# Final join of the two expert-total tables: the loads, the add, its semaphores and its waiters

A Trainium2 kernel in raw Bass, reviewed for correctness before it was run.

## The reference

~~~python
import numpy as np
import jax
import jax.numpy as jnp
def _softmax(x, axis=-1):
    return jax.nn.softmax(x, axis=axis)
def _gelu(x):
    return jax.nn.gelu(x, approximate=True)
def _silu(x):
    return jax.nn.silu(x)
def _sigmoid(x):
    return jax.nn.sigmoid(x)
def _layernorm(x, axis=-1, eps=1e-05):
    m = jnp.mean(x, axis=axis, keepdims=True)
    v = jnp.var(x, axis=axis, keepdims=True)
    return (x - m) / jnp.sqrt(v + eps)
def _scatter_add(tgt, idx, src, axis=0):
    return tgt.at[idx].add(src)
def _segment_sum(src, seg, n):
    return jax.ops.segment_sum(src, seg, n)
kernel_name = 'mk_decoder_postln_d1_seqx_r4_87b41d'
def setup_inputs(seed: int=0):
    np.random.seed(seed)
    _w = jnp.asarray
    def _rec_inputs():
        import jax
        import jax.numpy as jnp
        _rk = jax.random.key(seed)
        x = 7.22e-05 + 1 * jax.random.normal(jax.random.fold_in(_rk, 1), (32, 128, 256), jnp.float32)
        _lenS = 128 - jax.random.randint(jax.random.fold_in(_rk, 7), (32,), 0, max(1, 128 // 4) + 1, jnp.int32)
        _lenS2 = 128 - jax.random.randint(jax.random.fold_in(_rk, 8), (32,), 0, max(1, 128 // 4) + 1, jnp.int32)
        _ctx_1024P = jax.random.normal(jax.random.fold_in(_rk, 11), (32, 16, 256), jnp.float32)
        _ctx_1024c = jax.random.dirichlet(jax.random.fold_in(_rk, 511), 0.3 * jnp.ones((16,), jnp.float32), (32, 128))
        _ctx_1024t = jnp.einsum('bsk,bkd->bsd', _ctx_1024c, _ctx_1024P)
        _ctx_1024t = _ctx_1024t * jax.lax.rsqrt(jnp.mean(jnp.square(_ctx_1024t)) + 1e-12) * 0.953939
        ctx_1024 = 4.13588e-05 + 0.999923 * (_ctx_1024t + 0.3 * jax.random.normal(jax.random.fold_in(_rk, 611), (32, 128, 256), jnp.float32))
        return (x, ctx_1024)
    x, ctx_1024 = _rec_inputs()
    def _L0_attn_setup():
        import jax, jax.numpy as jnp
        import numpy as np
        NUM_HEADS = 16
        USE_MASKING = True
        NEG_INF = -1000000000.0
        key = jax.random.key(seed)
        k1, k2 = jax.random.split(key)
        B, S, D = (2, 512, 256)
        x = jax.random.normal(k1, (B, S, D), dtype=jnp.float32)
        qkv_weights = jax.random.normal(k2, (D, 3 * D), dtype=jnp.float32) * (1.0 / np.sqrt(D))
        return {'x': x, 'qkv_weights': qkv_weights}
    _L0_attn_all = _L0_attn_setup()
    _L0_attn_in = {k: v for k, v in _L0_attn_all.items() if k in ('qkv_weights',)}
    del _L0_attn_all
    def _L0_xattn_setup():
        import jax, jax.numpy as jnp
        import numpy as np
        EMBED_DIM = 256
        HEAD_DIM = 256
        GAMMA = 0.96875
        THETA = 10000.0
        SCALE_BASE = 512.0
        def _dup_interleave(x):
            return jnp.repeat(x, 2, axis=-1)
        def _rotate_half(x):
            x_even = x[..., ::2]
            x_odd = x[..., 1::2]
            return jnp.stack((-x_odd, x_even), axis=-1).reshape(x.shape)
        def _xpos(x, offset=0, inverse_scale=False):
            l = x.shape[-2]
            half = HEAD_DIM // 2
            scale_vec = (jnp.arange(0, HEAD_DIM, 2, dtype=jnp.float32) + 0.4 * HEAD_DIM) / (1.4 * HEAD_DIM)
            pos = jnp.arange(offset, offset + l, dtype=jnp.float32)
            scale = scale_vec[None, :] ** (pos / SCALE_BASE)[:, None]
            freqs = 1.0 / THETA ** (jnp.arange(half, dtype=jnp.float32) / half)
            sin_in = pos[:, None] * freqs[None, :]
            sin, cos = (jnp.sin(sin_in), jnp.cos(sin_in))
            if inverse_scale:
                scale = 1.0 / scale
            return x * _dup_interleave(cos * scale) + _rotate_half(x) * _dup_interleave(sin * scale)
        def _decay_mask(l, gamma):
            idx = jnp.arange(l, dtype=jnp.float32)
            diff = idx[:, None] - idx[None, :]
            return jnp.where(diff >= 0, gamma ** diff, 0.0)
        key = jax.random.key(seed)
        k1, k2, k3, k4, k5, k6 = jax.random.split(key, 6)
        B, L = (4, 512)
        s = 1.0 / np.sqrt(EMBED_DIM)
        return {'q': jax.random.normal(k1, (B, L, EMBED_DIM), dtype=jnp.float32), 'k': jax.random.normal(k2, (B, L, EMBED_DIM), dtype=jnp.float32), 'v': jax.random.normal(k3, (B, L, EMBED_DIM), dtype=jnp.float32), 'Wq': jax.random.normal(k4, (EMBED_DIM, HEAD_DIM), dtype=jnp.float32) * s, 'Wk': jax.random.normal(k5, (EMBED_DIM, HEAD_DIM), dtype=jnp.float32) * s, 'Wv': jax.random.normal(k6, (EMBED_DIM, HEAD_DIM), dtype=jnp.float32) * s}
    _L0_xattn_all = _L0_xattn_setup()
    _L0_xattn_in = {k: v for k, v in _L0_xattn_all.items() if k in ('Wq', 'Wk', 'Wv')}
    del _L0_xattn_all
    def _L0_ffn_setup():
        import jax, jax.numpy as jnp
        import numpy as np
        D_MODEL = 256
        FFN = 256
        N_EXPERTS = 8
        N_SHARED = 1
        TOP_K = 2
        B, S = (2, 512)
        def _swiglu(h):
            a, b = jnp.split(h, 2, axis=-1)
            return jax.nn.silu(a) * b
        key = jax.random.key(seed)
        ks = jax.random.split(key, 12)
        sc = 0.02
        return {'x': jax.random.normal(ks[0], (B, S, D_MODEL), dtype=jnp.float32), 'gate_w': jax.random.normal(ks[1], (D_MODEL, N_EXPERTS), dtype=jnp.float32) * sc, 'gate_b': jnp.zeros((N_EXPERTS,), dtype=jnp.float32), 'sw1': jax.random.normal(ks[2], (N_SHARED, D_MODEL, 2 * FFN), dtype=jnp.float32) * sc, 'sb1': jnp.zeros((N_SHARED, 2 * FFN), dtype=jnp.float32), 'sw2': jax.random.normal(ks[3], (N_SHARED, FFN, D_MODEL), dtype=jnp.float32) * sc, 'sb2': jnp.zeros((N_SHARED, D_MODEL), dtype=jnp.float32), 'rw1': jax.random.normal(ks[4], (N_EXPERTS, D_MODEL, 2 * FFN), dtype=jnp.float32) * sc, 'rb1': jnp.zeros((N_EXPERTS, 2 * FFN), dtype=jnp.float32), 'rw2': jax.random.normal(ks[5], (N_EXPERTS, FFN, D_MODEL), dtype=jnp.float32) * sc, 'rb2': jnp.zeros((N_EXPERTS, D_MODEL), dtype=jnp.float32)}
    _L0_ffn_all = _L0_ffn_setup()
    _L0_ffn_in = {k: v for k, v in _L0_ffn_all.items() if k in ('gate_w', 'gate_b', 'sw1', 'sb1', 'sw2', 'sb2', 'rw1', 'rb1', 'rw2', 'rb2')}
    del _L0_ffn_all
    return {'x': x, 'ctx_1024': ctx_1024, 'L0_attn_qkv_weights': _L0_attn_in['qkv_weights'], 'L0_xattn_Wq': _L0_xattn_in['Wq'], 'L0_xattn_Wk': _L0_xattn_in['Wk'], 'L0_xattn_Wv': _L0_xattn_in['Wv'], 'L0_ffn_gate_w': _L0_ffn_in['gate_w'], 'L0_ffn_gate_b': _L0_ffn_in['gate_b'], 'L0_ffn_sw1': _L0_ffn_in['sw1'], 'L0_ffn_sb1': _L0_ffn_in['sb1'], 'L0_ffn_sw2': _L0_ffn_in['sw2'], 'L0_ffn_sb2': _L0_ffn_in['sb2'], 'L0_ffn_rw1': _L0_ffn_in['rw1'], 'L0_ffn_rb1': _L0_ffn_in['rb1'], 'L0_ffn_rw2': _L0_ffn_in['rw2'], 'L0_ffn_rb2': _L0_ffn_in['rb2']}
def reference(x, ctx_1024, L0_attn_qkv_weights, L0_xattn_Wq, L0_xattn_Wk, L0_xattn_Wv, L0_ffn_gate_w, L0_ffn_gate_b, L0_ffn_sw1, L0_ffn_sb1, L0_ffn_sw2, L0_ffn_sb2, L0_ffn_rw1, L0_ffn_rb1, L0_ffn_rw2, L0_ffn_rb2):
    import jax
    import jax.numpy as jnp
    def _L0_attn_ref(x, qkv_weights):
        import jax, jax.numpy as jnp
        import numpy as np
        NUM_HEADS = 16
        USE_MASKING = True
        NEG_INF = -1000000000.0
        B, S, D = x.shape
        H = NUM_HEADS
        Dh = D // H
        qkv = jnp.einsum('bsd,de->bse', x, qkv_weights)
        qkv = qkv.reshape(-1, 3 * D)
        pre_q = qkv[:, 0 * D:1 * D].reshape(-1, S, H, Dh)
        pre_k = qkv[:, 1 * D:2 * D].reshape(-1, S, H, Dh)
        pre_v = qkv[:, 2 * D:3 * D].reshape(-1, S, H, Dh)
        q = jnp.transpose(pre_q, (0, 2, 1, 3)).reshape(-1, S, Dh)
        v = jnp.transpose(pre_v, (0, 2, 1, 3)).reshape(-1, S, Dh)
        k = jnp.transpose(pre_k, (0, 2, 3, 1)).reshape(-1, S, Dh)
        scale = jnp.asarray(np.sqrt(Dh), dtype=x.dtype)
        a = jnp.einsum('aib,ajb->aij', q, k) / scale
        if USE_MASKING:
            tril = jnp.tril(jnp.ones((S, S), dtype=x.dtype))[None]
            a = tril * a + NEG_INF * (1.0 - tril)
        a = jax.nn.softmax(a, axis=-1)
        heads = jnp.einsum('aij,ajb->aib', a, v)
        heads = heads.reshape(-1, H, S, Dh)
        heads = jnp.transpose(heads, (0, 2, 1, 3)).reshape(-1, S, D)
        return heads
    def _L0_xattn_ref(q, k, v, Wq, Wk, Wv):
        import jax, jax.numpy as jnp
        import numpy as np
        EMBED_DIM = 256
        HEAD_DIM = 256
        GAMMA = 0.96875
        THETA = 10000.0
        SCALE_BASE = 512.0
        def _dup_interleave(x):
            return jnp.repeat(x, 2, axis=-1)
        def _rotate_half(x):
            x_even = x[..., ::2]
            x_odd = x[..., 1::2]
            return jnp.stack((-x_odd, x_even), axis=-1).reshape(x.shape)
        def _xpos(x, offset=0, inverse_scale=False):
            l = x.shape[-2]
            half = HEAD_DIM // 2
            scale_vec = (jnp.arange(0, HEAD_DIM, 2, dtype=jnp.float32) + 0.4 * HEAD_DIM) / (1.4 * HEAD_DIM)
            pos = jnp.arange(offset, offset + l, dtype=jnp.float32)
            scale = scale_vec[None, :] ** (pos / SCALE_BASE)[:, None]
            freqs = 1.0 / THETA ** (jnp.arange(half, dtype=jnp.float32) / half)
            sin_in = pos[:, None] * freqs[None, :]
            sin, cos = (jnp.sin(sin_in), jnp.cos(sin_in))
            if inverse_scale:
                scale = 1.0 / scale
            return x * _dup_interleave(cos * scale) + _rotate_half(x) * _dup_interleave(sin * scale)
        def _decay_mask(l, gamma):
            idx = jnp.arange(l, dtype=jnp.float32)
            diff = idx[:, None] - idx[None, :]
            return jnp.where(diff >= 0, gamma ** diff, 0.0)
        qh = _xpos(q @ Wq, offset=0, inverse_scale=False)
        kh = _xpos(k @ Wk, offset=0, inverse_scale=True)
        vh = v @ Wv
        L = qh.shape[-2]
        mask = _decay_mask(L, GAMMA)
        scores = jnp.einsum('bld,bmd->blm', qh, kh) * mask[None, :, :]
        return scores @ vh
    def _L0_ffn_ref(x, gate_w, gate_b, sw1, sb1, sw2, sb2, rw1, rb1, rw2, rb2):
        import jax, jax.numpy as jnp
        import numpy as np
        D_MODEL = 256
        FFN = 256
        N_EXPERTS = 8
        N_SHARED = 1
        TOP_K = 2
        B, S = (2, 512)
        def _swiglu(h):
            a, b = jnp.split(h, 2, axis=-1)
            return jax.nn.silu(a) * b
        hs = jnp.einsum('bsd,ndf->nbsf', x, sw1) + sb1[:, None, None, :]
        shared_out = jnp.einsum('nbsf,nfd->bsd', _swiglu(hs), sw2) + sb2.sum(0)
        probs = jax.nn.softmax(x @ gate_w + gate_b, axis=-1)
        topk_probs, topk_idx = jax.lax.top_k(probs, TOP_K)
        cw = jnp.sum(jax.nn.one_hot(topk_idx, N_EXPERTS, dtype=x.dtype) * topk_probs[..., None], axis=2)
        hr = jnp.einsum('bsd,edf->ebsf', x, rw1) + rb1[:, None, None, :]
        out_e = jnp.einsum('ebsf,efd->ebsd', _swiglu(hr), rw2) + rb2[:, None, None, :]
        routed_out = jnp.einsum('ebsd,bse->bsd', out_e, cw)
        return shared_out + routed_out
    x = _layernorm(x + _L0_attn_ref(x, L0_attn_qkv_weights), axis=-1)
    x = _layernorm(x + _L0_xattn_ref(x, ctx_1024, ctx_1024, L0_xattn_Wq, L0_xattn_Wk, L0_xattn_Wv), axis=-1)
    x = _layernorm(x + _L0_ffn_ref(x, L0_ffn_gate_w, L0_ffn_gate_b, L0_ffn_sw1, L0_ffn_sb1, L0_ffn_sw2, L0_ffn_sb2, L0_ffn_rw1, L0_ffn_rb1, L0_ffn_rw2, L0_ffn_rb2), axis=-1)
    return x
_drawn_inputs = setup_inputs
def setup_inputs(seed=0):
    import zlib
    import numpy as np
    out = dict(_drawn_inputs(seed))
    spreads = {'L0_ffn_gate_b': (0.0, 0.561),
     'L0_ffn_sb1': (0.0, 0.8),
     'L0_ffn_sb2': (0.0, 0.352),
     'L0_ffn_rb1': (0.0, 0.8),
     'L0_ffn_rb2': (0.0, 0.99)}
    factors = {'L0_ffn_sw1': 3.098, 'L0_ffn_sw2': 3.075, 'L0_ffn_rw1': 8.0, 'L0_ffn_rw2': 8.0}
    for name, (base, spread) in spreads.items():
        noise = np.random.default_rng([zlib.crc32(name.encode()), seed]).standard_normal(out[name].shape)
        drawn = base * np.exp(spread * noise) if base else spread * noise
        out[name] = jnp.asarray(drawn.astype(out[name].dtype))
    for name, factor in factors.items():
        out[name] = (out[name] * factor).astype(out[name].dtype)
    return out
~~~

## The kernel before

This version passed the check below.

Parts that the change does not touch are left out, as marked.

~~~python
from contextlib import ExitStack
import numpy as np
import concourse.bass as bass
from concourse import mybir
F32 = mybir.dt.float32
BF16 = mybir.dt.bfloat16
U32 = mybir.dt.uint32
I32 = mybir.dt.int32
ALU = mybir.AluOpType
ACT = mybir.ActivationFunctionType
AX_X = mybir.AxisListType.X
P = 128
B, S, D = 32, 128, 256
DC = D // P
H, DH = 16, 16
NU = S // DH
GB = P // DH
NG = B // GB
NE, TOPK, FFN = 8, 2, 256
VW = 32
CG = P // VW
BANK = 512
REGION = B * S + P
TILES = B * S * TOPK // P + NE - 1
IDLE_ROW = NE * REGION
IDLE = TILES - B * S * TOPK // P
XROWS = IDLE_ROW + IDLE * P
PACKET = D + 5
SLOTS = 12
GROUPS = [(lo, 4) for lo in range(0, B - 4, 4)] + [(B - 4, 2), (B - 2, 2)]
MAX_ORDER = (1, 0, 3, 2)
ROWS = B * S
QB = 4
NQ = B // QB
EARLY = 4
EPS = 1e-5
NEG_INF = -1000000000.0
GAMMA, THETA, SCALE_BASE = 0.96875, 10000.0, 512.0
assert S == P and GB * DH == P and H * DH == D
def shape_tables():
# ... lines 41 to 55 left out
    f32 = np.concatenate([ident, decay, rot_cos, rot_sin,
                          np.tile(np.arange(NE), (P, 1)), np.tile(np.arange(NE) * REGION, (P, 1)),
                          i[:, None], np.tile((np.arange(NE)[None, :] <= np.arange(NE)[:, None]).reshape(-1), (P, 1)),
                          np.tile(np.arange(TILES), (P, 1)), np.tile(np.arange(TILES) * P, (P, 1)),
# ... lines 60 to 73 left out
def decoder_kernel(nc, x, ctx_turned, wqkv, xwq, xwk, xwv, gate_w, gate_b, sw1, sb1, sw2, sb2,
                   rw1, biases, rw2, table_f32, table_bf16, x_turned, x_blocks, out):
    ctx = ExitStack()
    with ctx:
        def sb(name, shape, dt=F32):
            return ctx.enter_context(nc.sbuf_tensor(name, shape, dt))
        def sem(name):
            return ctx.enter_context(nc.semaphore(name))
        k_dram = nc.dram_tensor("k_dram", (B, DH, GB, 2 * DH * NU), F32).ap()
        totals = [nc.dram_tensor(f"total{r}", (ROWS + P, D), F32).ap() for r in range(2)]
        x2T_dram = nc.dram_tensor("x2T_dram", (B, P, DC, P), F32).ap()
        sent = nc.dram_tensor("sent", (XROWS, PACKET), F32).ap()
        ps = ctx.enter_context(nc.psum_tensor("ps", [P, 8, BANK], F32))
        SCORE = [ps[:, u, :] for u in range(4)]
        PROBT = ps[:, 4, :]
        HEADS_T = ps[:, 5, :].rearrange("p (x t) -> p x t", t=P)
        HEADS = ps[:, 5, :].rearrange("p (h v) -> p h v", v=VW)
        QV = ps[:, 6, :]
        Q_TURNED = ps[:, 6, 0:D].rearrange("p (r t) -> p r t", t=P)
        SCX = ps[:, 7, 0:P]
        YX = ps[:, 6, 0:D]
        K_TURNED = ps[:, 7, 0:D].rearrange("p (r t) -> p r t", t=P)
        XV = ps[:, 7, D:2 * D]
        TR = ps[:, 7, 0:D]
        GATE = ps[:, 7, D:D + NE]
        PREFIX = ps[:, 7, D + NE:D + 5 * NE].rearrange("p (b e) -> p b e", e=NE)
        TOTAL = ps[:, 7, D + 5 * NE:D + 6 * NE]
# ... lines 101 to 122 left out
        BH, BY = NE * 2 * FFN, NE * D
# ... lines 124 to 141 left out
        SIDE = 2 * FFN // P + D
# ... lines 143 to 148 left out
        sb2_sb = sb("sb2_sb", [P, D])
        first_use = sb("first_use", [P, 6 * GB * D])
        def part(n, *dims):
            names = "abcd"[:len(dims)]
            return first_use[:, n * GB * D:(n + 1) * GB * D].rearrange(
                f"p ({' '.join(names)}) -> p {' '.join(names)}", **dict(zip(names, dims)))
        RW1 = NE * DC * 2 * FFN
        rw1_sb = first_use[:, 0:RW1]
        rw2_sb = first_use[:, RW1:RW1 + NE * FFN // P * D]
        assert RW1 + NE * FFN // P * D <= 6 * GB * D
        pT = sb("pT", [P, 4, 4, P])
# ... lines 160 to 183 left out
        rstd2 = sb("rstd2", [P, 2, 1])
        packets = sb("packets", [P, SLOTS, PACKET])
        neg_half = sb("neg_half", [P, QB])
        x2T = sb("x2T", [P, 2, DC, P])
# ... lines 188 to 199 left out
        base = sb("base", [P, NE])
        place = sb("place", [P, 2, 4, NE])
        mine = sb("mine", [P, 2, 4, TOPK, NE])
        pos = sb("pos", [P, B, TOPK], U32)
        zeros = sb("zeros", [P, PACKET])
        tail_rows = sb("tail_rows", [P, NE], U32)
        counts = sb("counts", [P, 4, NE])
        counts_i = sb("counts_i", [P, 2, NE], I32)
        upto = sb("upto", [P, NE, NE])
        passed = sb("passed", [P, TILES, NE])
        skipped = sb("skipped", [1, TILES, NE])
        tile_f = sb("tile_f", [P, 2, TILES])
        tile_e = sb("tile_e", [P, TILES])
        tile_expert = sb("tile_expert", [1, TILES], I32)
        tile_row = sb("tile_row", [1, TILES], I32)
        xg = sb("xg", [P, 4, PACKET])
        weight_part = sb("weight_part", [P, 4])
        weight = sb("weight", [P, 4])
        result_row = sb("result_row", [P, 4], U32)
        xgT = sb("xgT", [P, 2, DC, P])
        sil = attn_only[:, 2 * DC * 2 * FFN:2 * DC * 2 * FFN + 2 * FFN].rearrange("p (r f t) -> p r f t", r=2, f=FFN // P)
        ghT = sb("ghT", [P, 2, FFN // P, P])
        yg = sb("yg", [P, 2, D])
        yw = rot[:, :, :, :].rearrange("p r m t -> p (r m t)").rearrange("p (s d) -> p s d", d=D)
        x2T4 = prob[:, :, :, :].rearrange("p r h t -> p (r h t)").rearrange("p (q b c t) -> p q b c t", q=EARLY, b=QB, c=DC)
        ssil = pT[:, :, :, :].rearrange("p u n t -> p (u n t)").rearrange("p (q f t) -> p q f t", q=2, f=FFN // P)
        sgh = sb("sgh", [P, 2, FFN // P, QB * P])
        fin = first_use[:, 0:B * D].rearrange("p (b d) -> p b d", d=D)
        def odd_of(q):
            lo = q % 4 * QB * D
            return (first_use[:, B * D + lo:B * D + lo + QB * D] if q < 4 else attn_only[:, lo:lo + QB * D]
                    ).rearrange("p (b d) -> p b d", d=D)
        bn3 = sb("bn3", [P, NQ, QB, 6])
        mv3 = sb("mv3", [P, NQ, QB, 2])
        var3 = sb("var3", [P, NQ, QB])
        rstd3 = sb("rstd3", [P, NQ, QB])
        shift3 = sb("shift3", [P, NQ, QB])
        ident_in = sem("ident_in")
        tables_in = sem("tables_in")
        w_in = sem("w_in")
        xw_in = sem("xw_in")
        consts_set = sem("consts_set")
        first_in = [sem(f"first_in{j}") for j in range(4)]
        xTu_in = [sem(f"xTu_in{g}") for g in range(NG)]
        wk_in = sem("wk_in")
        cT_in = [sem("cT_in0"), sem("cT_in1")]
        k_made = sem("k_made")
        kk_set = sem("kk_set")
        k_stored = [sem("k_stored_first"), sem("k_stored_rest")]
        xT_in = [sem("xT_in0"), sem("xT_in1")]
        xn_in = [sem("xn_in0"), sem("xn_in1")]
        kp_in = [sem("kp_in0"), sem("kp_in1")]
        qv_made = sem("qv_made")
        q_set = sem("q_set")
        v_set = sem("v_set")
        scored = sem("scored")
# ... lines 256 to 302 left out
        lmax_set = sem("lmax_set")
        gexp_set = sem("gexp_set")
        ginv_set = sem("ginv_set")
        gprob_set = sem("gprob_set")
        top_p_set = sem("top_p_set")
        top_i_set = sem("top_i_set")
        top_f_set = sem("top_f_set")
        pick_set = sem("pick_set")
        picks_set = sem("picks_set")
        place_set = sem("place_set")
        zeros_set = sem("zeros_set")
        part_set = sem("part_set")
        weight_set = sem("weight_set")
        packet_row = sem("packet_row")
        mine_set = sem("mine_set")
        pos_set = sem("pos_set")
        sent_in = [sem(f"sent_in{i}") for i in range(SLOTS)]
        zeros_sent = sem("zeros_sent")
        zeros_put = sem("zeros_put")
        zeros_laid = sem("zeros_laid")
        idle_sent = sem("idle_sent")
        plan_step = sem("plan_step")
        xg_in = [sem(f"xg_in{i}") for i in range(4)]
        row_added = [sem("row_added_even"), sem("row_added_odd")]
        joined = sem("joined")
        xg_turned = sem("xg_turned")
        xgT_set = sem("xgT_set")
        hid_made = sem("hid_made")
        sil_set = sem("sil_set")
        gh_set = sem("gh_set")
        w_first_set = sem("w_first_set")
        w_second_set = sem("w_second_set")
        yg_made = sem("yg_made")
        yg_set = sem("yg_set")
        yw_set = sem("yw_set")
        x2T4_in = [sem(f"x2T4_in{i}") for i in range(EARLY)]
        kept_stored = sem("kept_stored")
        fin_in = [sem(f"fin_in{q}") for q in range(NQ)]
        shid_made = sem("shid_made")
        ssil_set = sem("ssil_set")
        sgh_set = sem("sgh_set")
        sy_made = sem("sy_made")
        sy_added = sem("sy_added")
        bn3_set = sem("bn3_set")
        mv3_set = sem("mv3_set")
        rstd3_set = sem("rstd3_set")
        shift3_set = sem("shift3_set")
        y3_set = sem("y3_set")
        PLAN_STEPS = 15
        TAILS_POOL, TAILS_SP = NE // 4, NE // 4 + 3 * NE // 8
        out_stored = sem("out_stored")
        block = ctx.enter_context(nc.Block())
        FIRST_STEP, END_STEP = -2, group_step(len(GROUPS) - 1) + 5
        def live(t):
            return 0 <= t < B
        def expd_count(t, u):
            return 4 * t + MAX_ORDER.index(u) + 1
        def after(eng, what, count):
            if not isinstance(count, int) or count > 0:
                eng.wait_ge(what, count)
        def kk_of(g):
            return first_use[:, g * GB * D:(g + 1) * GB * D]
        @block.sync
        def _(eng):
# ... lines 367 to 395 left out
            def step(n):
# ... lines 397 to 401 left out
                if live(t):
# ... lines 403 to 407 left out
                    for j in range(GB):
                        lo = 16 * j
                        eng.dma_start(kp[lo:lo + DH, t % 2, j % 2, :, :].rearrange("p a u -> p (a u)"),
                                      k_dram[t, :, j, :]).then_inc(kp_in[t % 2], 16)
# ... lines 412 to 447 left out
                if live(t):
                    if t >= EARLY * QB:
                        eng.wait_ge(x2b_set, t + 1)
                        eng.dma_start(totals[0][t * S:(t + 1) * S, :], x2b[:, t % 2, :]).then_inc(x2_stored[t % 2], 16)
                    eng.wait_ge(x2T_set, t + 1)
                    eng.dma_start(x2T_dram[t], x2T[:, t % 2, :, :]).then_inc(x2T_stored[t % 2], 16)
# ... lines 454 to 468 left out
            def store_kept(q):
                eng.wait_ge(sy_added, 2 * q + 2)
                eng.dma_start(totals[0][q * QB * S:(q + 1) * QB * S, :].rearrange("(b p) d -> p b d", p=P),
                              kept[:, q * QB:(q + 1) * QB, :]).then_inc(kept_stored, 16)
            for q in range(EARLY - 2):
                store_kept(q)
            eng.wait_ge(plan_step, PLAN_STEPS)
            for slot in range(SLOTS):
                eng.wait_ge(sent_in[slot], 32 * len(range(slot, B, SLOTS)))
            eng.wait_ge(zeros_sent, 16 * TAILS_POOL)
            eng.wait_ge(zeros_put, 16 * (TAILS_SP - TAILS_POOL))
# ... lines 480 to 483 left out
                after(eng, yg_set, i - 3)
                after(eng, packet_row, i - 3)
                after(eng, weight_set, i - 3)
                row = eng.value_load(tile_row[0:1, bass.ds(i, 1)], min_val=0, max_val=XROWS - P)
                eng.dma_start(xg[:, slot, :], sent[bass.ds(row, P), :]).then_inc(xg_in[slot], 16)
                e = eng.value_load(tile_expert[0:1, bass.ds(i, 1)], min_val=0, max_val=NE - 1)
                eng.dma_start(side[:, slot, :], biases[bass.ds(e * P, P), :]).then_inc(side_in[slot], 16)
            for i in range(3):
                load(i, i)
            for q in range(EARLY - 2, EARLY):
                store_kept(q)
            load(3, 3)
            for i in range(4, 8):
                load(i, i % 4)
                eng.wait_ge(shid_made, 2 * (i - 4) + 2)
                load_turned(EARLY + i - 4)
            with eng.Fori(2, TILES // 4) as k:
                for n in range(4):
                    load(4 * k + n, n)
            for i in range(TILES // 4 * 4, TILES):
                load(i, i % 4)
            for r in range(2):
                eng.wait_ge(row_added[r], 16 * ((TILES + 1 - r) // 2))
            for q in range(NQ):
                for half, place in enumerate((fin[:, q * QB:(q + 1) * QB, :], odd_of(q))):
                    eng.dma_start(place, totals[half][q * QB * S:(q + 1) * QB * S, :].rearrange("(b p) d -> p b d", p=P)
                                  ).then_inc(fin_in[q], 16)
            for q in range(NQ):
                eng.wait_ge(y3_set, (q + 1) * QB)
                eng.dma_start(out[q * QB:(q + 1) * QB].rearrange("b p d -> p b d"), fin[:, q * QB:(q + 1) * QB, :]
                              ).then_inc(out_stored, 16)
            eng.wait_ge(out_stored, 16 * NQ)
        @block.gpsimd
        def _(eng):
            eng.memset(neg_half[:, :], -0.5)
            eng.memset(zeros[:, :], 0.0)
            eng.memset(gate_b_sb[:, NE:3 * NE], 0.0)
            eng.memset(va[:, :, :, :], 0.0).then_inc(consts_set, 1)
            eng.wait_ge(consts_set, 1)
            eng.memset(va[:, :, :, DH:DH + 1], 1.0)
            eng.memset(kp[:, :, :, :, :], 0.0).then_inc(consts_set, 1)
            eng.wait_ge(consts_set, 2)
            def turn_into(t, m, made, done):
                eng.wait_ge(made, 2 * t + 2)
                after(eng, scx_made, t - 1)
                for e in range(2):
                    eng.tensor_tensor(rot[:, t % 2, m + e, :], ra[:, t % 2, m + e, :], rb[:, t % 2, m + 1 - e, :],
                                      ALU.add).then_inc(done, 1)
            def step(n):
                if n == 2:
                    eng.wait_ge(zeros_set, 1)
                    eng.dma_start(sent[IDLE_ROW:XROWS, :].rearrange("(n p) d -> p n d", p=P),
                                  zeros[:, :].unsqueeze(1).broadcast_to([P, IDLE, PACKET])).then_inc(idle_sent, 16)
                    eng.dma_start(totals[0][ROWS:ROWS + P, :], zeros[:, 0:D]).then_inc(idle_sent, 16)
                if n == 8:
                    eng.dma_start(totals[1][:, :].rearrange("(n p) d -> p n d", p=P),
                                  zeros[:, 0:D].unsqueeze(1).broadcast_to([P, B + 1, D])).then_inc(idle_sent, 16)
                t = n - 5
                if live(t):
# ... lines 543 to 545 left out
                    after(eng, x2_stored[t % 2], (t - EARLY * QB) // 2 * 16)
                    eng.tensor_tensor(kept[:, t, :] if t < EARLY * QB else x2b[:, t % 2, :], packets[:, t % SLOTS, 0:D],
                                      sb2_sb[:, :], ALU.add).then_inc(x2b_set, 1)
                for t in sent_at(n):
                    eng.wait_ge(pos_set, group_of(t) + 1)
                    eng.wait_ge(scored, 4 * min(n + 1, B))
                    for j in range(TOPK):
                        eng.indirect_dma_start(sent, bass.IndirectOffsetOnAxis(ap=pos[:, t, j:j + 1], axis=0),
                                               packets[:, t % SLOTS, :], None).then_inc(sent_in[t % SLOTS], 16)
                t = n - 3
                if live(t):
# ... lines 557 to 572 left out
            def tile_weight(i, slot):
                eng.wait_ge(part_set, i + 1)
                eng.tensor_tensor(weight[:, slot:slot + 1], weight_part[:, slot:slot + 1], xg[:, slot, D + 3:D + 4],
                                  ALU.add).then_inc(weight_set, 1)
            def wait_rows(i, r, added):
                eng.wait_ge(yw_set, i + 1)
                eng.wait_ge(packet_row, i + 1)
                after(eng, row_added[r], 16 * added)
            def add_rows(slot):
                eng.indirect_dma_start(totals[slot % 2], bass.IndirectOffsetOnAxis(ap=result_row[:, slot:slot + 1], axis=0),
                                       yw[:, slot, :], None, compute_op=ALU.add).then_inc(row_added[slot % 2], 16)
            for i in range(2):
                tile_weight(i, i)
            for r in range(2):
                eng.wait_ge(x2_stored[r], 16 * (B - EARLY * QB) // 2)
            eng.wait_ge(idle_sent, 48)
            eng.wait_ge(kept_stored, 16 * EARLY)
            def tiles(k, many=4):
                for n in range(many):
                    i = 4 * k + n
                    wait_rows(i, n % 2, 2 * k + n // 2)
                    tile_weight(i + 2, (n + 2) % 4)
                    add_rows(n)
            tiles(0)
            with eng.Fori(1, TILES // 4) as k:
                tiles(k)
            assert TILES % 4 == 3
            tiles(TILES // 4, 1)
            for i in range(TILES - 2, TILES):
                wait_rows(i, i % 2, i // 2)
                add_rows(i % 4)
            def root(q):
                eng.wait_ge(mv3_set, (q + 1) * (QB + 1))
                eng.tensor_tensor(rstd3[:, q, :], var3[:, q, :], neg_half[:, :], ALU.pow).then_inc(rstd3_set, 1)
            def join(q):
                eng.wait_ge(fin_in[q], 32)
                rows = fin[:, q * QB:(q + 1) * QB, :]
                eng.tensor_tensor(rows, rows, odd_of(q), ALU.add).then_inc(joined, 1)
            join(0)
            join(1)
            root(0)
            join(2)
            root(1)
            join(3)
            root(2)
            join(4)
            join(5)
            root(3)
            join(6)
            root(4)
            join(7)
            root(5)
            root(6)
            root(7)
        @block.tensor
        def _(eng):
            def project_k(g, j, bank):
                for i in range(2):
                    for c in range(DC):
                        mm = eng.matmul(ps[:, bank, i * D:(i + 1) * D].rearrange("p (g c d) -> p g c d", c=2, d=DH),
                                        xTu[g][:, 2 * j + i, c, :, :].rearrange("p b i -> p (b i)"),
                                        wqkv_sb[:, c, D:2 * D].rearrange("p (c g d) -> p g c d", c=2, d=DH),
                                        start=(c == 0), stop=(c == DC - 1))
                mm.then_inc(k_made, 1)
            for g in range(NG - 1):
                eng.wait_ge(xTu_in[g] if g else wk_in, 16)
                for j in range(4):
                    if g == 0:
                        eng.wait_ge(first_in[j], 16)
                    else:
                        eng.wait_ge(kk_set, (g - 1) * 4 + j + 1)
                    project_k(g, j, 4 + j)
# ... lines 645 to 693 left out
            def weigh(t):
# ... lines 695 to 701 left out
                mm.then_inc(heads_made, 1)
            def shared_half(q, f, half, bank):
                if f == 0 and half == 0:
                    eng.wait_ge(x2T4_in[q % EARLY], q // EARLY * 16 + 16)
# ... lines 706 to 877 left out
            shared_output(3, 4)
            eng.wait_ge(base_set, len(GROUPS) + 1)
            eng.wait_ge(res2_set, B)
            eng.wait_ge(sgh_set, 2 * EARLY)
            eng.wait_ge(sy_added, 2 * EARLY)
            eng.wait_ge(plan_step, PLAN_STEPS)
            XGT = ps[:, 7, 0:D]
# ... lines 885 to 1117 left out
        def _(eng):
# ... lines 1119 to 1144 left out
            def add_eps(t, mv, mv_set):
                eng.wait_ge(mv_set, 2 * t + 1)
                eng.tensor_scalar(mv[:, t % 2, 1:2], mv[:, t % 2, 1:2], EPS, None, ALU.add).then_inc(mv_set, 1)
            def largest_logit(q):
                size = GROUPS[q][1]
# ... lines 1150 to 1156 left out
            def sum_gates(q):
                size = GROUPS[q][1]
                eng.wait_ge(gexp_set, q + 1)
                eng.tensor_reduce(gsum[:, q % 2, 0:size], gexp[:, q % 2, 0:size, :], AX_X, ALU.add).then_inc(gsum_set, 1)
            def invert_gates(q):
                size = GROUPS[q][1]
# ... lines 1163 to 1169 left out
            def top_probs(q):
                lo, size = GROUPS[q]
                eng.wait_ge(gprob_set, q + 1)
                for j in range(size):
                    eng.max(top_p[:, lo + j, :], gprob[:, q % 2, j, :]).then_inc(top_p_set, 1)
            def top_experts(q):
                lo, size = GROUPS[q]
                for j in range(size):
                    eng.wait_ge(top_p_set, lo + j + 1)
                    eng.max_index(top_i[:, q % 2, j, :], top_p[:, lo + j, :], gprob[:, q % 2, j, :]).then_inc(top_i_set, 1)
            def end_packets(q):
                lo, size = GROUPS[q]
                slot = lo % SLOTS
                eng.wait_ge(top_i_set, lo + size)
                eng.tensor_copy(packets[:, slot:slot + size, D + 1:D + 3], top_i[:, q % 2, 0:size, 0:TOPK]).then_inc(top_f_set, 1)
                eng.tensor_copy(packets[:, slot:slot + size, D + 3], top_p[:, lo:lo + size, 0])
                eng.tensor_tensor(packets[:, slot:slot + size, D + 4], top_p[:, lo:lo + size, 1], top_p[:, lo:lo + size, 0],
                                  ALU.subtract)
                eng.tensor_copy(packets[:, slot:slot + size, D], result_rows[:, lo:lo + size])
            def pick_experts(q):
                lo, size = GROUPS[q]
                slot = lo % SLOTS
                eng.wait_ge(top_f_set, q + 1)
                eng.tensor_tensor(pick[:, q % 2, 0:size, :, :],
# ... lines 1194 to 1196 left out
            def count_picks(q):
                size = GROUPS[q][1]
                eng.wait_ge(pick_set, q + 1)
                eng.tensor_tensor(picks[:, q % 2, 0:size, :], pick[:, q % 2, 0:size, 0, :], pick[:, q % 2, 0:size, 1, :],
                                  ALU.add).then_inc(picks_set, 1)
            def places(q):
                size = GROUPS[q][1]
                eng.wait_ge(prefix_made, q + 1)
                eng.wait_ge(base_set, q + 1)
                eng.wait_ge(x1T_set, min(group_step(q) + 2, B))
                eng.tensor_tensor(place[:, q % 2, 0:size, :], PREFIX[:, 0:size, :],
                                  base[:, :].unsqueeze(1).broadcast_to([P, size, NE]), ALU.add).then_inc(place_set, 1)
                eng.wait_ge(place_set, q + 1)
                eng.tensor_tensor(base[:, :], base[:, :], TOTAL, ALU.add).then_inc(base_set, 1)
            def my_places(q):
                size = GROUPS[q][1]
                eng.tensor_tensor(mine[:, q % 2, 0:size, :, :], pick[:, q % 2, 0:size, :, :],
                                  place[:, q % 2, 0:size, :].unsqueeze(2).broadcast_to([P, size, TOPK, NE]),
                                  ALU.mult).then_inc(mine_set, 1)
            def positions(q):
                lo, size = GROUPS[q]
                eng.wait_ge(mine_set, q + 1)
                with nc.allow_low_precision(reason="a whole number below 2**24, summed in float32: exact"):
                    eng.tensor_reduce(pos[:, lo:lo + size, :], mine[:, q % 2, 0:size, :, :], AX_X, ALU.add).then_inc(pos_set, 1)
            def lay_mask(t, u):
                eng.wait_ge(expd, expd_count(t - 1, u))
                eng.tensor_copy(SCORE[u].rearrange("p (h j) -> p h j", j=P), causal_bf).then_inc(near_laid, 1)
            def shared_gate(q, f, bank):
                eng.wait_ge(ssil_set, 2 * q + f + 1)
                after(eng, sy_made, 2 * (q - 2) + 2)
                eng.scalar_tensor_tensor(out=sgh[:, q % 2, f, :], in0=ps[:, bank + 1, :], scalar=sb1_sb[:, 2 + f:3 + f],
                                         in1=ssil[:, q % 2, f, :], op0=ALU.add, op1=ALU.mult).then_inc(sgh_set, 1)
            def add_shared(q, bank):
                if q < EARLY:
                    eng.wait_ge(x2b_set, (q + 1) * QB)
                else:
                    eng.wait_ge(joined, q + 1)
                for i in range(2):
                    rows = (kept if q < EARLY else fin)[:, q * QB + 2 * i:q * QB + 2 * i + 2, :].rearrange("p b d -> p (b d)")
                    eng.wait_ge(sy_made, 2 * q + i + 1)
                    eng.tensor_tensor(rows, ps[:, bank + i, :], rows, ALU.add).then_inc(sy_added, 1)
            def shared_between(n):
                if n == B + 1:
                    shared_gate(0, 0, 0)
                if n == B + 2:
                    shared_gate(0, 1, 2)
                if n == B + 3:
                    shared_gate(1, 0, 0)
                if n == B + 4:
                    add_shared(0, 4)
                if n == B + 5:
                    shared_gate(1, 1, 2)
                if n == B + 6:
                    shared_gate(2, 0, 0)
                if n == B + 7:
                    add_shared(1, 4)
            def step(n):
                t2, t3, t4, t5 = n - 2, n - 3, n - 4, n - 5
                r2, r4 = t2 % 2, t4 % 2
                if live(n):
                    for u in MAX_ORDER[:3]:
# ... lines 1258 to 1260 left out
                if n == 0:
                    for j, bank in enumerate((4, 5, 7)):
                        out_k(NG - 1, j, bank)
                if n == 1:
# ... lines 1265 to 1279 left out
                if live(t2):
                    eng.wait_ge(att_set, t2 + 1)
                    eng.wait_ge(xn_in[r2], t2 // 2 * 16 + 16)
                    eng.tensor_tensor(res1[:, r2, :], att[:, r2, :], xn[:, r2, :], ALU.add).then_inc(res1_set, 1)
                    eng.wait_ge(res1_set, t2 + 1)
                    eng.bn_stats(bn1[:, r2, :], res1[:, r2, :]).then_inc(bn1_set, 1)
                if live(t4):
                    eng.wait_ge(yx_made, t4 + 1)
                    eng.tensor_tensor(res2[:, r4, :], YX, x1[:, r4, :], ALU.add).then_inc(res2_set, 1)
                if live(t2):
                    aggregate(t2, bn1, mv1, bn1_set, mv1_set)
# ... lines 1291 to 1301 left out
                if live(t5):
                    q = group_of(t5)
                    eng.wait_ge(gate_made, t5 + 1)
                    eng.tensor_tensor(gc[:, q % 2, t5 - GROUPS[q][0], :], GATE, gate_b_sb[:, 0:NE], ALU.add).then_inc(gc_set, 1)
                if live(n) and live(n + 1):
                    lay_mask(n + 1, 0)
# ... lines 1308 to 1329 left out
            def planned(ins):
                steps[0] += 1
                ins.then_inc(plan_step, 1)
                eng.wait_ge(plan_step, steps[0])
            eng.wait_ge(base_set, len(GROUPS) + 1)
            planned(eng.tensor_scalar(tail_rows[:, :], base[:, :], lane_id, None, ALU.add))
            planned(eng.tensor_tensor(counts[:, 0, :], base[:, :], region_rows, ALU.subtract))
            planned(eng.tensor_scalar(counts_i[:, 0, :], counts[:, 0, :], float(P - 1), None, ALU.add))
            planned(eng.tensor_scalar(counts_i[:, 1, :], counts_i[:, 0, :], P.bit_length() - 1, None, ALU.arith_shift_right))
            planned(eng.tensor_copy(counts[:, 1, :], counts_i[:, 1, :]))
            shared_gate(2, 1, 2)
            planned(eng.tensor_tensor(upto[:, :, :], counts[:, 1, :].unsqueeze(1).broadcast_to([P, NE, NE]),
                                      not_later, ALU.mult))
            planned(eng.tensor_reduce(counts[:, 2, :], upto[:, :, :], AX_X, ALU.add))
            planned(eng.tensor_scalar(counts[:, 3, :], counts[:, 1, :], -float(P), float(REGION), ALU.mult, ALU.add))
            planned(eng.tensor_tensor(passed[:, :, :], counts[:, 2, :].unsqueeze(1).broadcast_to([P, TILES, NE]),
                                      tile_ids.unsqueeze(2).broadcast_to([P, TILES, NE]), ALU.is_le))
            planned(eng.tensor_reduce(tile_f[:, 0, :], passed[:, :, :], AX_X, ALU.add))
            shared_gate(3, 0, 0)
            planned(eng.tensor_scalar(tile_e[:, :], tile_f[:, 0, :], float(NE - 1), None, ALU.min))
            planned(eng.tensor_copy(tile_expert[:, :], tile_e[0:1, :]))
            planned(eng.tensor_tensor(skipped[:, :, :], passed[0:1, :, :],
                                      counts[0:1, 3, :].unsqueeze(1).broadcast_to([1, TILES, NE]), ALU.mult))
            planned(eng.tensor_reduce(tile_f[0:1, 1, :], skipped[:, :, :], AX_X, ALU.add))
            planned(eng.tensor_tensor(tile_row[:, :], tile_f[0:1, 1, :], tile_rows[0:1, :], ALU.add))
            assert steps[0] == PLAN_STEPS
            add_shared(2, 4)
# ... lines 1357 to 1362 left out
            def gated(i, slot, loads, f):
# ... lines 1364 to 1369 left out
                eng.scalar_tensor_tensor(out=ghT[:, r, f, :], in0=ps[:, 2 * r + 1, f * P:(f + 1) * P],
                                         scalar=side[:, slot, FFN // P + f:FFN // P + f + 1], in1=sil[:, r, f, :],
                                         op0=ALU.add, op1=ALU.mult).then_inc(gh_set, 1)
            def weight_parts(i, slot, loads):
                eng.wait_ge(xg_in[slot], loads * 16)
# ... lines 1375 to 1380 left out
            def out_y(i, slot):
                r = slot % 2
                eng.wait_ge(yg_made, i + 1)
                after(eng, yw_set, i - 1)
                eng.tensor_tensor(yg[:, r, :], ps[:, 4 + r, 0:D], side[:, slot, 2 * FFN // P:SIDE], ALU.add).then_inc(yg_set, 1)
            def expert(i):
                return eng.value_load(tile_expert[0:1, bass.ds(i, 1)], min_val=0, max_val=NE - 1)
            def tiles(k, many=4):
                first, last = isinstance(k, int) and k == 0, isinstance(k, int) and k == TILES // 4
                for n in range(many):
                    i = 4 * k + n
                    ends = last and n == many - 1
                    for f in range(FFN // P):
                        gated(i, n, k + 1, f)
                    if not ends:
                        weight_parts(i + 1, (n + 1) % 4, k + 1 + (n + 1) // 4)
                    if not last or n + 2 < many:
                        weights_second(i + 2, n % 2, expert(i + 2))
                    if not (first and n == 0):
                        out_y(i - 1, (n - 1) % 4)
                        rows_of(i - 1, (n - 1) % 4, 2 * k + (n - 3) // 2)
            for i in range(2):
                weights_second(i, i, expert(i))
            weight_parts(0, 0, 1)
            for k in range(2):
                tiles(k)
            with eng.Fori(2, TILES // 4) as k:
                tiles(k)
            tiles(TILES // 4, TILES % 4)
            out_y(TILES - 1, (TILES - 1) % 4)
            rows_of(TILES - 1, (TILES - 1) % 4, (TILES - 1) // 2 - 1)
            def moments(q):
                if q < EARLY:
                    eng.wait_ge(joined, q + 1)
                for b in range(QB):
                    if q >= EARLY:
                        eng.wait_ge(sy_added, 2 * q + b // 2 + 1)
                    eng.bn_stats(bn3[:, q, b, :], fin[:, q * QB + b, :]).then_inc(bn3_set, 1)
                eng.wait_ge(bn3_set, (q + 1) * QB)
                for b in range(QB):
                    eng.bn_aggr(mv3[:, q, b, :], bn3[:, q, b, :]).then_inc(mv3_set, 1)
                eng.wait_ge(mv3_set, (q + 1) * QB + q)
                eng.tensor_scalar(var3[:, q, :], mv3[:, q, :, 1], EPS, None, ALU.add).then_inc(mv3_set, 1)
            def shifts(q):
                eng.wait_ge(rstd3_set, q + 1)
                eng.scalar_tensor_tensor(out=shift3[:, q, :], in0=mv3[:, q, :, 0], scalar=-1.0, in1=rstd3[:, q, :],
                                         op0=ALU.mult, op1=ALU.mult).then_inc(shift3_set, 1)
            assert EARLY == 4 and NQ == 8
            shared_gate(4, 0, 6)
            shared_gate(4, 1, 0)
            shared_gate(5, 0, 6)
            moments(0)
            moments(1)
            shifts(0)
            shared_gate(5, 1, 0)
            moments(2)
            shifts(1)
            shared_gate(6, 0, 6)
# ... lines 1439 to 1456 left out
_INS = ['x', 'ctx_1024', 'L0_attn_qkv_weights', 'L0_xattn_Wq', 'L0_xattn_Wk', 'L0_xattn_Wv', 'L0_ffn_gate_w',
        'L0_ffn_gate_b', 'L0_ffn_sw1', 'L0_ffn_sb1', 'L0_ffn_sw2', 'L0_ffn_sb2', 'L0_ffn_rw1', 'L0_ffn_rb1',
        'L0_ffn_rw2', 'L0_ffn_rb2']
def kernel(**inputs):
# ... lines 1461 to 1467 left out
    arrays["table_bf16"] = table_bf16.astype(ml_dtypes.bfloat16)
    rows = arrays["x"]
    arrays["x_turned"] = np.ascontiguousarray(rows.reshape(B, S, DC, P).transpose(0, 3, 2, 1))
    arrays["x_blocks"] = np.ascontiguousarray(rows.reshape(NG, GB, NU, DH, DC, P).transpose(0, 5, 2, 4, 1, 3)
                                              ).reshape(NG, P, NU, DC * GB * DH)
    arrays["ctx_1024"] = np.ascontiguousarray(arrays["ctx_1024"].reshape(B, S, DC, P).transpose(0, 3, 2, 1))
# ... lines 1474 to 1478 left out
    args = [nc.dram_tensor(f"in_{name}", a.shape, mybir.dt.from_np(a.dtype), kind="ExternalInput").ap()
            for name, a in arrays.items()]
    out = nc.dram_tensor("out_0", (B, S, D), F32, kind="ExternalOutput").ap()
    decoder_kernel(nc, *args, out)
    r = _run(nc, [{f"in_{name}": a for name, a in arrays.items()}], core_ids=[0])
    return r.results[0]["out_0"]
~~~

## The change

The last phase adds the odd-tile expert totals to the even-tile totals before the third layer norm. Instead of loading both halves into SBUF and adding them with a GpSimd `tensor_tensor`, the kernel loads only `totals[0]` into `fin`. A GpSimd DMA then accumulates `totals[1]` straight onto it. The second landing buffer `odd_of` goes away, and the completion of each quarter-batch join is counted on the finished `sent_in` semaphores, so no new semaphores are needed.

~~~diff
--- before.py
+++ after.py
@@ -224,12 +224,8 @@
         x2T4 = prob[:, :, :, :].rearrange("p r h t -> p (r h t)").rearrange("p (q b c t) -> p q b c t", q=EARLY, b=QB, c=DC)
         ssil = pT[:, :, :, :].rearrange("p u n t -> p (u n t)").rearrange("p (q f t) -> p q f t", q=2, f=FFN // P)
         sgh = sb("sgh", [P, 2, FFN // P, QB * P])
         fin = first_use[:, 0:B * D].rearrange("p (b d) -> p b d", d=D)
-        def odd_of(q):
-            lo = q % 4 * QB * D
-            return (first_use[:, B * D + lo:B * D + lo + QB * D] if q < 4 else attn_only[:, lo:lo + QB * D]
-                    ).rearrange("p (b d) -> p b d", d=D)
         bn3 = sb("bn3", [P, NQ, QB, 6])
         mv3 = sb("mv3", [P, NQ, QB, 2])
         var3 = sb("var3", [P, NQ, QB])
         rstd3 = sb("rstd3", [P, NQ, QB])
@@ -323,9 +319,11 @@
         idle_sent = sem("idle_sent")
         plan_step = sem("plan_step")
         xg_in = [sem(f"xg_in{i}") for i in range(4)]
         row_added = [sem("row_added_even"), sem("row_added_odd")]
-        joined = sem("joined")
+        joined = sent_in[0:NQ]
+        def joined_count(q):
+            return 32 * len(range(q, B, SLOTS)) + 16
         xg_turned = sem("xg_turned")
         xgT_set = sem("xgT_set")
         hid_made = sem("hid_made")
         sil_set = sem("sil_set")
@@ -504,11 +502,11 @@
                 load(i, i % 4)
             for r in range(2):
                 eng.wait_ge(row_added[r], 16 * ((TILES + 1 - r) // 2))
             for q in range(NQ):
-                for half, place in enumerate((fin[:, q * QB:(q + 1) * QB, :], odd_of(q))):
-                    eng.dma_start(place, totals[half][q * QB * S:(q + 1) * QB * S, :].rearrange("(b p) d -> p b d", p=P)
-                                  ).then_inc(fin_in[q], 16)
+                eng.dma_start(fin[:, q * QB:(q + 1) * QB, :],
+                              totals[0][q * QB * S:(q + 1) * QB * S, :].rearrange("(b p) d -> p b d", p=P)
+                              ).then_inc(fin_in[q], 16)
             for q in range(NQ):
                 eng.wait_ge(y3_set, (q + 1) * QB)
                 eng.dma_start(out[q * QB:(q + 1) * QB].rearrange("b p d -> p b d"), fin[:, q * QB:(q + 1) * QB, :]
                               ).then_inc(out_stored, 16)
@@ -604,11 +602,12 @@
             def root(q):
                 eng.wait_ge(mv3_set, (q + 1) * (QB + 1))
                 eng.tensor_tensor(rstd3[:, q, :], var3[:, q, :], neg_half[:, :], ALU.pow).then_inc(rstd3_set, 1)
             def join(q):
-                eng.wait_ge(fin_in[q], 32)
-                rows = fin[:, q * QB:(q + 1) * QB, :]
-                eng.tensor_tensor(rows, rows, odd_of(q), ALU.add).then_inc(joined, 1)
+                eng.wait_ge(fin_in[q], 16)
+                eng.dma_start(fin[:, q * QB:(q + 1) * QB, :],
+                              totals[1][q * QB * S:(q + 1) * QB * S, :].rearrange("(b p) d -> p b d", p=P),
+                              accum_op=ALU.add).then_inc(joined[q], 16)
             join(0)
             join(1)
             root(0)
             join(2)
@@ -1229,9 +1228,9 @@
             def add_shared(q, bank):
                 if q < EARLY:
                     eng.wait_ge(x2b_set, (q + 1) * QB)
                 else:
-                    eng.wait_ge(joined, q + 1)
+                    eng.wait_ge(joined[q], joined_count(q))
                 for i in range(2):
                     rows = (kept if q < EARLY else fin)[:, q * QB + 2 * i:q * QB + 2 * i + 2, :].rearrange("p b d -> p (b d)")
                     eng.wait_ge(sy_made, 2 * q + i + 1)
                     eng.tensor_tensor(rows, ps[:, bank + i, :], rows, ALU.add).then_inc(sy_added, 1)
@@ -1410,9 +1409,9 @@
             out_y(TILES - 1, (TILES - 1) % 4)
             rows_of(TILES - 1, (TILES - 1) % 4, (TILES - 1) // 2 - 1)
             def moments(q):
                 if q < EARLY:
-                    eng.wait_ge(joined, q + 1)
+                    eng.wait_ge(joined[q], joined_count(q))
                 for b in range(QB):
                     if q >= EARLY:
                         eng.wait_ge(sy_added, 2 * q + b // 2 + 1)
                     eng.bn_stats(bn3[:, q, b, :], fin[:, q * QB + b, :]).then_inc(bn3_set, 1)
~~~

## The check

The check is the build for the chip, then a run in the instruction-level simulator with its race detector on. The run must end, and the outputs must be finite and agree with the reference within bounds. The ways it can end:

A. it passes
B. a data race: two accesses to the same memory (SBUF, PSUM or DRAM) that nothing orders, a PSUM bank conflict among them
C. a semaphore race: a wait that different increments can meet, or an increment or clear that is not ordered with a wait and can change what the wait sees
D. deadlock or hang: instructions wait on each other for ever, whether the build finds the cycle, the simulator stops, or the run times out
E. NaN or inf turns up in an output or on the way
F. wrong values: finite, but they differ from the reference by more than the check allows
G. a read of memory that was never written or still holds another tile's data, or an access out of bounds
H. the build refuses the kernel: no space, an operand or instruction that the hardware rules do not allow, or a check of the builder such as low-precision accumulation
I. the chip stops the program with an error

## The review, before the run

**Semaphore reuse, the place of most risk.** `joined = sent_in[0:NQ]` takes slots 0 to 7 of 12.
- Each packet sends two indirect DMAs of 16. Slot s serves t = s, s+12 and s+24, and s+24 ≤ 31 holds for every s ≤ 7. That makes three packets, or 96.
- `joined_count(q)` is 32·3 + 16 = 112. The wait therefore needs all six sends and the whole join DMA; no partial set of increments reaches 112.
- The join's increment must not satisfy an older wait on the same semaphore. SP waits `sent_in[slot]` at 96 before its first tile load, and much later issues the `fin` loads. GpSimd issues join q only after `fin_in[q]`, which those loads raise. So SP's wait precedes the increment.
- The waits that protect `packets` slots are partly out of view. A slot's last reuse needs 64, and it must come before the packet is written, sent and counted in the 96, so it lies on the same chain.

**`fin_in`.** It now receives one DMA of 16 per q, and `join` waits 16. The old value 32 appears in no visible line.

**`fin` contents.** SP writes quarter q and `fin_in[q]` orders GpSimd behind it. The accumulate then reads and writes the same bytes. The DMA page of the Trainium skill warns that an accumulate beside another access of its bytes loses data, and that sharing a queue does not order two DMAs. Here the first DMA's full count is awaited before the second is issued. Quarters are disjoint, and each element is named once in a DMA.

**Readers after the join.** For q < 4, `moments` waits `joined[q]`. For q ≥ 4, `add_shared` waits it, and `moments` then waits `sy_added`. Both are on Vector. The output store waits `y3_set`, which comes after the statistics.

**`totals[1]`.** Its writers are the zero fill (`idle_sent` 48, awaited by GpSimd) and the odd-tile scatter-adds. TILES is 71, so there are 36 even and 35 odd tiles. SP waits 16·36 and 16·35 before any `fin` load, and GpSimd inherits that order through `fin_in[q]`. Moving the read from SP to GpSimd loses no edge.

**Old contents of the `fin` region.** `fin` covers columns 0 to 8191 of `first_use`, exactly `rw1_sb` (8·2·512). The load still follows all `row_added` increments, as before. Dropping `odd_of` only removes writes to the `rw2_sb` and `attn_only` regions.

**Deadlock.** SP issues all eight loads without waiting between them. GpSimd keeps the order join 0, join 1, root 0, join 2 and so on. `join` now returns at issue, so it blocks later roots less than before. `root(q)` needs `moments(q)`, whose join was issued earlier. No new cycle appears.

**Build rules.** The DMA page ties per-element accumulate to the software path, and this DMA is on `block.gpsimd`. Both sides are float32, so there is no cast. The SBUF side is `[128, 4, 256]` with partitions in dim 0, the same shape SP used. It makes 512 runs of 1 KiB per side, far below the existing zero fill of 128·33 runs on the same queue. Runs of 256 elements are below the 2048 limit the page gives for the accumulate unit. The keyword is `accum_op`, where the indirect form in this kernel uses `compute_op`. That spelling is not confirmed by the visible lines.

**Names.** `sent_in` is built before `joined`. A leftover `eng.wait_ge(joined, ...)` in the omitted lines would fail at build because `joined` is now a list. Both visible waits were converted.

**Numerics.** The sum is the same one float32 add per element, even total plus odd total. No uninitialised bytes enter: `totals[1]` is zero-filled over all B+1 blocks, and `fin` is loaded first.

**Least trust.** The shared semaphore `sent_in[q]` with its base of 96, then the builder's acceptance of a plain accumulating DMA into SBUF. The first closes by count and by order.

Chances: A 85%, B 3%, C 4%, D 2%, E 0.5%, F 1.5%, G 1%, H 2.5%, I 0.5%.

Forecast: A

## The result

The version passed the check.

## An earlier try

An earlier version of this change failed with a semaphore race:

~~~text
SemaphoreRace: Pool (I-2186) waits for semaphore $244 fin_in >= 16, which can be met by SP (I-1305) (incremented it to 16) and also by SP (I-1312) (incremented it to 128): on hardware the wait may pass after either.
~~~

From that version to this one:

~~~diff
--- before.py
+++ after.py
@@ -314,32 +314,34 @@
         pos_set = sem("pos_set")
         sent_in = [sem(f"sent_in{i}") for i in range(SLOTS)]
         zeros_sent = sem("zeros_sent")
         zeros_put = sem("zeros_put")
         zeros_laid = sem("zeros_laid")
         idle_sent = sem("idle_sent")
         plan_step = sem("plan_step")
         xg_in = [sem(f"xg_in{i}") for i in range(4)]
         row_added = [sem("row_added_even"), sem("row_added_odd")]
-        joined = [sem(f"joined{q}") for q in range(NQ)]
+        joined = sent_in[0:NQ]
+        def joined_count(q):
+            return 32 * len(range(q, B, SLOTS)) + 16
         xg_turned = sem("xg_turned")
         xgT_set = sem("xgT_set")
         hid_made = sem("hid_made")
         sil_set = sem("sil_set")
         gh_set = sem("gh_set")
         w_first_set = sem("w_first_set")
         w_second_set = sem("w_second_set")
         yg_made = sem("yg_made")
         yg_set = sem("yg_set")
         yw_set = sem("yw_set")
         x2T4_in = [sem(f"x2T4_in{i}") for i in range(EARLY)]
         kept_stored = sem("kept_stored")
-        fin_in = sem("fin_in")
+        fin_in = [sem(f"fin_in{q}") for q in range(NQ)]
         shid_made = sem("shid_made")
         ssil_set = sem("ssil_set")
         sgh_set = sem("sgh_set")
         sy_made = sem("sy_made")
         sy_added = sem("sy_added")
         bn3_set = sem("bn3_set")
         mv3_set = sem("mv3_set")
         rstd3_set = sem("rstd3_set")
         shift3_set = sem("shift3_set")
@@ -497,19 +499,19 @@
                 for n in range(4):
                     load(4 * k + n, n)
             for i in range(TILES // 4 * 4, TILES):
                 load(i, i % 4)
             for r in range(2):
                 eng.wait_ge(row_added[r], 16 * ((TILES + 1 - r) // 2))
             for q in range(NQ):
                 eng.dma_start(fin[:, q * QB:(q + 1) * QB, :],
                               totals[0][q * QB * S:(q + 1) * QB * S, :].rearrange("(b p) d -> p b d", p=P)
-                              ).then_inc(fin_in, 16)
+                              ).then_inc(fin_in[q], 16)
             for q in range(NQ):
                 eng.wait_ge(y3_set, (q + 1) * QB)
                 eng.dma_start(out[q * QB:(q + 1) * QB].rearrange("b p d -> p b d"), fin[:, q * QB:(q + 1) * QB, :]
                               ).then_inc(out_stored, 16)
             eng.wait_ge(out_stored, 16 * NQ)
         @block.gpsimd
         def _(eng):
             eng.memset(neg_half[:, :], -0.5)
             eng.memset(zeros[:, :], 0.0)
@@ -595,19 +597,19 @@
             assert TILES % 4 == 3
             tiles(TILES // 4, 1)
             for i in range(TILES - 2, TILES):
                 wait_rows(i, i % 2, i // 2)
                 add_rows(i % 4)
             def root(q):
                 eng.wait_ge(mv3_set, (q + 1) * (QB + 1))
                 eng.tensor_tensor(rstd3[:, q, :], var3[:, q, :], neg_half[:, :], ALU.pow).then_inc(rstd3_set, 1)
             def join(q):
-                eng.wait_ge(fin_in, 16 * (q + 1))
+                eng.wait_ge(fin_in[q], 16)
                 eng.dma_start(fin[:, q * QB:(q + 1) * QB, :],
                               totals[1][q * QB * S:(q + 1) * QB * S, :].rearrange("(b p) d -> p b d", p=P),
                               accum_op=ALU.add).then_inc(joined[q], 16)
             join(0)
             join(1)
             root(0)
             join(2)
             root(1)
             join(3)
@@ -1221,19 +1223,19 @@
             def shared_gate(q, f, bank):
                 eng.wait_ge(ssil_set, 2 * q + f + 1)
                 after(eng, sy_made, 2 * (q - 2) + 2)
                 eng.scalar_tensor_tensor(out=sgh[:, q % 2, f, :], in0=ps[:, bank + 1, :], scalar=sb1_sb[:, 2 + f:3 + f],
                                          in1=ssil[:, q % 2, f, :], op0=ALU.add, op1=ALU.mult).then_inc(sgh_set, 1)
             def add_shared(q, bank):
                 if q < EARLY:
                     eng.wait_ge(x2b_set, (q + 1) * QB)
                 else:
-                    eng.wait_ge(joined[q], 16)
+                    eng.wait_ge(joined[q], joined_count(q))
                 for i in range(2):
                     rows = (kept if q < EARLY else fin)[:, q * QB + 2 * i:q * QB + 2 * i + 2, :].rearrange("p b d -> p (b d)")
                     eng.wait_ge(sy_made, 2 * q + i + 1)
                     eng.tensor_tensor(rows, ps[:, bank + i, :], rows, ALU.add).then_inc(sy_added, 1)
             def shared_between(n):
                 if n == B + 1:
                     shared_gate(0, 0, 0)
                 if n == B + 2:
                     shared_gate(0, 1, 2)
@@ -1402,19 +1404,19 @@
             for k in range(2):
                 tiles(k)
             with eng.Fori(2, TILES // 4) as k:
                 tiles(k)
             tiles(TILES // 4, TILES % 4)
             out_y(TILES - 1, (TILES - 1) % 4)
             rows_of(TILES - 1, (TILES - 1) % 4, (TILES - 1) // 2 - 1)
             def moments(q):
                 if q < EARLY:
-                    eng.wait_ge(joined[q], 16)
+                    eng.wait_ge(joined[q], joined_count(q))
                 for b in range(QB):
                     if q >= EARLY:
                         eng.wait_ge(sy_added, 2 * q + b // 2 + 1)
                     eng.bn_stats(bn3[:, q, b, :], fin[:, q * QB + b, :]).then_inc(bn3_set, 1)
                 eng.wait_ge(bn3_set, (q + 1) * QB)
                 for b in range(QB):
                     eng.bn_aggr(mv3[:, q, b, :], bn3[:, q, b, :]).then_inc(mv3_set, 1)
                 eng.wait_ge(mv3_set, (q + 1) * QB + q)
                 eng.tensor_scalar(var3[:, q, :], mv3[:, q, :, 1], EPS, None, ALU.add).then_inc(mv3_set, 1)
~~~

## Why

The pass rests on four places.

**The loads of `totals[0]` and their counter.** SP issues eight `fin` loads with no wait between them. The earlier try counted all eight on one `fin_in`, and Pool waited `16 * (q + 1)`. The detector refused the first of those waits. It could be met by `SP (I-1305) (incremented it to 16)` and by `SP (I-1312) (incremented it to 128)`. 128 is 8 · 16, and the numbers span eight instructions, which matches the eight loads.

A DMA's 16 arrives in parts, so sixteen increments gathered from several loads do not prove that the rows of q = 0 have landed. Now each load ends in `.then_inc(fin_in[q], 16)` and `join` waits `eng.wait_ge(fin_in[q], 16)`. Only one DMA feeds that semaphore, so 16 means that this load has landed. The accumulate, which reads `fin` before adding, therefore starts on loaded bytes.

**The borrowed `sent_in` counters.** For q from 0 to 7, `len(range(q, B, SLOTS))` is 3, since t is q, q+12 and q+24, and 7+24 is 31. Six sends of 16 make 96 and the join makes 112. `joined_count(q)` is exactly 112, so it cannot be met without the whole join DMA.

The older SP wait at 96, `eng.wait_ge(sent_in[slot], 32 * len(range(slot, B, SLOTS)))`, must not be met with the join's help. SP passes it before its first tile load, long before the `fin` loads. Join q is issued only after `fin_in[q]`, which such a load raises. So the 96 is complete and observed before the join can add anything.

**The read of `totals[1]`.** This read moved from SP to GpSimd. With 71 tiles, 36 are even and 35 odd. SP waits 576 and 560 on `row_added` before any `fin` load, and Pool takes that order through `fin_in[q]`.

**The readers.** For q below 4 `moments` waits `joined[q]`. For q of 4 and above `add_shared` waits it, and `moments` waits `sy_added`. The output store waits `y3_set`. The value is still one float32 add of the same two operands per element.

**Slips that would have broken it, not run.** Keeping `eng.wait_ge(joined[q], 16)` after the switch to `sent_in` would let the wait pass on old sends, before the join. Keeping the old `eng.wait_ge(fin_in[q], 32)` would wait for ever, since only 16 now arrives.

**Not settled.** The earlier try stopped at `fin_in`, so no run shows whether its eight separate `joined` semaphores were sound. The runs also do not show that borrowing `sent_in` was needed. Room is a likely reason: `fin_in` was `$244`, and eleven further semaphores down to `out_stored` would end at 255 if numbered in order. Splitting both lists would add seven more. That is an inference, not run. Any waits on `sent_in` that protect packet slots lie in lines left out. The pass covers them, but the text does not show them.

## On a chip

The order of load, accumulate and read rests on full completion counts, which the Trainium skill's "DMA: Bandwidth & Descriptors" gives as the ordering that holds on hardware. Whether the chip's accumulating DMA rounds its float32 add as the simulator does, and whether this join is faster than the old one, rests on nothing shown.

## The review in hindsight

The forecast was right. The deciding step was the count on the borrowed semaphore: "no partial set of increments reaches 112", joined to the order argument that "SP's wait precedes the increment" through `fin_in[q]`.

One step left short: the `fin_in` paragraph checks that one DMA of 16 arrives per q and that 16 is awaited. The sums alone also balanced in the earlier try, which failed at this very place with a single counter for eight loads. The point that makes it safe is that each `fin_in[q]` has one DMA as its only source. The review states the fact ("one DMA of 16 per q") and uses it under `fin` contents ("the first DMA's full count is awaited"), without saying why one shared counter would fail.

The doubt over the spelling `accum_op` is closed by the pass.

## What to carry to other kernels

When several DMAs are in flight together, do not count them on one semaphore and wait for a prefix of the total: later transfers can supply the increments. Give each transfer its own semaphore, or wait only for the sum of all of them. When a finished semaphore is borrowed for further DMAs of the same engine, as here, add its full old count to the new threshold, and show that no older wait on it can be met with the new increment's help; here every older wait has passed before the new increment can be issued. Before an accumulating DMA, wait for the full count of the DMA that filled its destination.
